# A change to a kernel

A Trainium2 kernel in Tile. Each change is traced through the code before it is run; then its result is given, and at the end why.

## The inputs

From the reference program:

~~~python
kernel_name = 'mk_conv_seq_d4_conv_nchw192_4d2840'
~~~

The reference program's inputs, by name, type and shape:

~~~text
x: float32 [4, 192, 64, 64]
L0_conv_gamma1: float32 [192]
L0_conv_beta1: float32 [192]
L0_conv_gamma2: float32 [192]
L0_conv_beta2: float32 [192]
L0_conv_temperature: float32 [6, 1, 1]
L0_conv_w_qkv: float32 [576, 192]
L0_conv_w_proj: float32 [192, 192]
L0_conv_w_p: float32 [18, 192, 3, 3]
L0_conv_b_p: float32 [18]
L0_conv_w_d: float32 [192, 192, 3, 3]
L0_conv_w_fc1: float32 [192, 768]
L0_conv_b_fc1: float32 [768]
L0_conv_w_fc2: float32 [768, 192]
L0_conv_b_fc2: float32 [192]
L1_conv_g_w: float32 [96, 192]
L1_conv_g_b: float32 [96]
L1_conv_theta_w: float32 [96, 192]
L1_conv_theta_b: float32 [96]
L1_conv_phi_w: float32 [96, 192]
L1_conv_phi_b: float32 [96]
L1_conv_W_w: float32 [192, 96]
L1_conv_W_b: float32 [192]
L2_conv_n1g: float32 [192]
L2_conv_n1b: float32 [192]
L2_conv_qkv_w: float32 [576, 192]
L2_conv_qkv_b: float32 [576]
L2_conv_temp: float32 [6, 1, 1]
L2_conv_rpb: float32 [225, 6]
L2_conv_proj_w: float32 [192, 192]
L2_conv_proj_b: float32 [192]
L2_conv_hft_w: float32 [192, 1, 3, 3]
L2_conv_hft_b: float32 [192]
L2_conv_n2g: float32 [192]
L2_conv_n2b: float32 [192]
L2_conv_fc1_w: float32 [768, 192]
L2_conv_fc1_b: float32 [768]
L2_conv_sgn_g: float32 [384]
L2_conv_sgn_b: float32 [384]
L2_conv_sg_w: float32 [384, 1, 3, 3]
L2_conv_sg_b: float32 [384]
L2_conv_fc2_w: float32 [192, 384]
L2_conv_fc2_b: float32 [192]
L3_conv_w1: float32 [48, 192]
L3_conv_gamma: float32 [48]
L3_conv_beta: float32 [48]
L3_conv_running_mean: float32 [48]
L3_conv_running_var: float32 [48]
L3_conv_w2: float32 [1728, 48]
L3_conv_b2: float32 [1728]
L3_conv_bias: float32 [192]
~~~

## The kernel

This version passes the check below. Parts that the changes do not touch are left out, as marked.

~~~python
from contextlib import ExitStack
import numpy as np
import concourse.bass as bass
import concourse.tile as tile
from concourse import mybir
from concourse.masks import make_identity
from concourse._compat import with_exitstack
F32 = mybir.dt.float32
I32 = mybir.dt.int32
AF = mybir.ActivationFunctionType
ALU = mybir.AluOpType
AX = mybir.AxisListType
PSUM = bass.MemoryType.PSUM
DRAM = bass.MemoryType.DRAM
# ... lines 15 to 22 stand in the diff
NT = 33
XNW = WP * WP + 4
MID = WP + 1
TROWS = 35 * 128
RING = 11
GATHER_STEPS = NT * 9 + 12
TAPS = [(0, 1), (2, 3), (4, 5), (6, 7), (8,)]
QN, G, EXTRA = 256, 4, 2
NQ, NG = HW // QN, HW // 128 // G
WS, STRIDE, PAD = 8, 6, 3
NWIN = 11
SW = STRIDE * NWIN + 2
WG = 4
_V96 = [
    ("l0_g1", 1), ("l0_b1", 1), ("l0_g2", 1), ("l0_b2", 1), ("l0_bfc2", 1), ("l0_temp", 1),
# ... lines 38 to 48 left out
def conv_seq_kernel(ctx: ExitStack, tc: tile.TileContext, a, out: bass.AP):
# ... lines 50 to 54 left out
    stats = ctx.enter_context(pool_of(name="stats", bufs=2))
    dram = ctx.enter_context(pool_of(name="tables", bufs=1, space=DRAM))
    def const(shape, name):
        return wpool.tile(shape, F32, tag=name, name=name)
    def load(name, shape, src):
        t = const(shape, name)
        nc.sync.dma_start(out=t, in_=src)
        return t
    n96 = sum(2 * n for _, n in _V96) + len(_V96_ONE)
    v96 = load("v96", [P, n96], a["v96"])
    V = {}
    at = 0
    for name, n in _V96:
        V[name] = v96[:, at : at + 2 * n].rearrange("p (k n) -> p k n", k=2)
        at += 2 * n
    for name in _V96_ONE:
        V[name] = v96[:, at : at + 1]
        at += 1
    def halves(name, pool=None):
        return halves_of(name, a[name].rearrange("(k p) n -> p k n", p=P), pool or wpool)
    def halves_of(name, src, pool):
        t = pool.tile(list(src.shape), F32, tag=name, name=name)
        nc.sync.dma_start(out=t, in_=src)
        return t
    def thick(name, m, pool):
        t = pool.tile([128, m, a[name].shape[1]], F32, tag=name, name=name)
        nc.sync.dma_start(out=t, in_=a[name].rearrange("(m p) n -> p m n", p=128))
        return t
    ident = const([128, 128], "ident")
# ... lines 84 to 89 stand in the diff
    nc.gpsimd.memset(ones, 1.0)
    spread = const([128, 4, 128], "spread")
    nc.gpsimd.memset(spread, 0.0)
    for j in range(4):
        nc.gpsimd.memset(spread[32 * j : 32 * j + 1, j, :], 1.0)
    eps = const([128, 1], "eps")
    nc.gpsimd.memset(eps, 1e-5)
    headmask = const([P, P], "headmask")
    nc.gpsimd.memset(headmask, NEG)
# ... lines 99 to 106 stand in the diff
        t = const(list(src.shape), name)
# ... lines 108 to 114 stand in the diff
        for name, m, n in _V128:
            V[name] = v128[:, at : at + m * n].rearrange("p (m n) -> p m n", m=m)
            at += m * n
        yield
        thetaT, phiT, gT = (late(n, a[n].rearrange("(k p) n -> p k n", p=P)) for n in ("thetaT", "phiT", "gT"))
        wW = late("wW", a["wW"])
        yield
        qkvT = const([P + 1, 2, 3 * C], "qkvT")
        in_turn(nc.sync.dma_start(out=qkvT[:P], in_=a["qkvT"].rearrange("(k p) n -> p k n", p=P)))
        in_turn(nc.sync.dma_start(out=qkvT[P : P + 1, 1, :], in_=a["qkvb"]))
        yield
        def folded(name, gamma, beta, bias_):
            n = a[name].shape[1]
            to = dram.tile([P, 2, n], F32, tag=f"scaled_{name}", name=f"scaled_{name}")
            b2 = const([128, n // 128], f"bias_{name}")
            with pool_of(name="fold", bufs=1) as fp, pool_of(name="foldps", bufs=1, space=PSUM) as pp:
                w = fp.tile([P, 2, n], F32, tag="w", name=f"w_{name}")
                in_turn(nc.sync.dma_start(out=w, in_=a[name].rearrange("(k p) n -> p k n", p=P)))
                p = pp.tile([128, n // 128], F32, tag="p", name=f"p_{name}")
                for m in range(n // 128):
                    for k in range(2):
                        nc.tensor.matmul(
                            p[:, m : m + 1], lhsT=w[:, k, bass.ts(m, 128)], rhs=beta[:, k], start=k == 0, stop=k == 1
                        )
                nc.vector.tensor_tensor(b2, p, bias_.rearrange("p m n -> p (m n)"), ALU.add)
                for k in range(2):
                    nc.vector.tensor_scalar_mul(w[:, k, :], w[:, k, :], gamma[:, k])
# ... lines 142 to 147 stand in the diff
        yield
        with pool_of(name="foldq", bufs=1, space=PSUM) as pp:
            p = pp.tile([128, 2, 512], F32, tag="p", name="p_qkv")
            n = 3 * C // 2
            for u in range(2):
                for k in range(2):
                    nc.tensor.matmul(
                        p[P : P + 1, u, 0:n], lhsT=V["l2_n1b"][:, k], rhs=qkvT[:P, k, bass.ts(u, n)], start=k == 0, stop=k == 1
                    )
            row = qkvT[P : P + 1, 1, :].rearrange("p (u n) -> p u n", u=2)
            nc.vector.tensor_tensor(row, row, p[P : P + 1, :, 0:n], ALU.add)
            for k in range(2):
                nc.vector.tensor_scalar_mul(qkvT[:P, k, :], qkvT[:P, k, :], V["l2_n1g"][:, k])
        yield
        outb = const([P, 2], "outb")
        with pool_of(name="outb", bufs=1, space=PSUM) as pp:
            p = pp.tile([P, 2], F32, tag="outb", name="pob")
            for h in range(2):
                nc.tensor.matmul(p[:, h : h + 1], lhsT=wW[:, bass.ts(h, P)], rhs=V["l1_gb"], start=True, stop=True)
            nc.vector.tensor_tensor(outb, p, V["l1_Wb"].rearrange("p k n -> p (k n)"), ALU.add)
        yield
        bias = const([128, 3, 2, WS * WS], "bias")
        N1 = 2 * WS - 1
        with pool_of(name="rpb", bufs=1) as rp:
            shifted = rp.tile([WS, HEADS, N1 * N1], F32, tag="shifted", name="shifted")
            n = N1 * N1 - WS + 1
            for iy in range(WS):
                in_turn(nc.sync.dma_start(
# ... lines 176 to 178 left out
            for e in range(HEADS):
                for ix in range(WS):
                    rows = shifted[:, e, :].rearrange("p (r c) -> p r c", c=N1)[:, WS - 1 - ix : 2 * WS - 1 - ix, 0:WS]
                    in_turn(nc.sync.dma_start(out=bias[WS * ix : WS * ix + WS, e % 3, e // 3, :], in_=rows))
                yield
        in_turn(nc.sync.dma_start(out=bias[64:128], in_=bias[0:64]))
        v48 = late("v48", a["v48"])
        yield
        headsel = const([128, 2, P], "headsel")
        nc.gpsimd.memset(headsel, 0.0)
        for h in range(2):
            for e in range(3):
                row = P + 2 * e + h
                in_turn(nc.sync.dma_start(out=headsel[row : row + 1, h, bass.ts(e, 32)], in_=ones[0:1, 0:32]))
        yield
        sel6 = const([128, 32], "sel6")
        for c in range(0, 32, HEADS):
            n = min(HEADS, 32 - c)
            in_turn(nc.sync.dma_start(out=sel6[P : P + HEADS, c : c + n], in_=ident[0:HEADS, 0:n]))
    def diagonals(name, w, m, taps, pool):
        p = w.shape[0]
        t = pool.tile([p, m, len(taps), p], F32, tag=f"diag_{name}", name=f"diag_{name}")
        for k in range(m):
            for j, tap in enumerate(taps):
# ... lines 203 to 205 left out
    with pool_of(name="zero", bufs=1) as zp:
        zero = zp.tile([128, 4 * C], F32, tag="zero", name="zero")
        nc.gpsimd.memset(zero, 0.0)
        for i in range(2):
            t = dram.tile([TROWS, 4 * C], F32, tag=f"table{i}", name=f"table{i}")
            first, last = 2 * WP + 2, WP + 1 + NT * 128
            nc.sync.dma_start(out=t[0:128], in_=zero)
            nc.sync.dma_start(out=t[128:first], in_=zero[: first - 128])
# ... lines 214 to 221 stand in the diff
            for j in range(4):
                nc.tensor.matmul(
                    pv[32 * j : 32 * j + 32, :], lhsT=mean[:, 0:32], rhs=sq[:, k, bass.ts(j, n // 4)],
                    start=k == 0, stop=k == m - 1,
                )
    def spread_quarters(r, n, p, ps, name):
        pb = ps.tile([128, 512], F32, tag="n", name=f"pb_{name}")[:p, :n]
        for j in range(4):
            nc.tensor.matmul(pb[:, bass.ts(j, n // 4)], lhsT=spread[:, j, :p], rhs=r, start=True, stop=True)
        return pb
    MEAN, DIFFERENCE, SQUARE, VARIANCE, INVERSE = range(5)
    def layer_norm_steps(src, n, dst, sb, ps, name, affine=None, rows=None, tag="v", bufs=2, own=""):
        pm = ps.tile([128, 512], F32, tag="n", name=f"pm_{name}")[:P, :n]
        for k in range(2):
            nc.tensor.matmul(pm, lhsT=mean192, rhs=src[:, k, :], start=k == 0, stop=k == 1)
        yield MEAN
        d = sb.tile([P, 2, 512], F32, tag=f"ln_d{own}", name=f"d_{name}", bufs=bufs)[:, :, :n]
        dst = d if dst is None else dst
        nc.vector.tensor_tensor(d, src, pm.unsqueeze(1).to_broadcast([P, 2, n]), ALU.subtract)
        yield DIFFERENCE
        sq = sb.tile([P, 2, 512], F32, tag=f"ln_sq{own}", name=f"sq_{name}")[:, :, :n]
        nc.scalar.activation(sq, d, AF.Square)
        yield SQUARE
        pv = ps.tile([128, 512], F32, tag=tag, name=f"pv_{name}", bufs=1)[:, 0 : n // 4]
        variances(pv, sq, mean192)
        r = sb.tile([128, 128], F32, tag="ln_r", name=f"r_{name}", bufs=2)[:, 0 : n // 4]
        nc.scalar.activation(r, pv, AF.Sqrt, bias=eps)
        yield VARIANCE
        nc.vector.reciprocal(r, r)
        yield INVERSE
        pb = spread_quarters(r, n, P, ps, name)
        for k in range(2):
            of, to, r = d[:, k, :], dst[:, k] if rows else dst[:, k, :], pb
            if rows:
                of, r = (t.rearrange("p (r c) -> p r c", r=rows) for t in (of, r))
            if affine is None:
                nc.vector.tensor_tensor(to, of, r, ALU.mult)
            else:
                nc.vector.tensor_tensor(of, of, r, ALU.mult)
                nc.scalar.activation(to, of, AF.Identity, bias=affine[1][:, k], scale=affine[0][:, k])
        return dst
# ... lines 263 to 270 left out
    def layer_norm(*args, **kw):
        return links(layer_norm_steps(*args, **kw))
    def given(b):
        return a["x"][b].rearrange("(k p) h w -> p k (h w)", p=P)
    def offsets(b, pool, kept=None, woven=False):
# ... lines 276 to 279 left out
        xn = big.tile([P, 2, XNW], F32, tag="x", name=f"xn_{b}")
        xnv = xn[:, :, 0 : WP * WP].rearrange("p k (r c) -> p k r c", r=WP)
        for k in range(2):
            nc.gpsimd.memset(xn[:, k, 0:MID], 0.0)
            nc.gpsimd.memset(xn[:, k, 65 * WP : XNW], 0.0)
            nc.gpsimd.memset(
                xn[:, k, 2 * WP - 1 : 65 * WP - 1].rearrange("p (r c) -> p r c", c=WP)[:, :, 0:2], 0.0
            )
            nc.gpsimd.memset(xnv[:, k, 64, 65:66], 0.0)
        with ExitStack() as s:
# ... lines 290 to 292 left out
            for i in range(NCH):
                xi = sb.tile([P, 2, CN], F32, tag="xi", name=f"xi_{b}_{i}", bufs=2)
                nc.sync.dma_start(out=xi, in_=given(b)[:, :, bass.ts(i, CN)])
                layer_norm(
                    xi, CN, xnv[:, :, 1 + 8 * i : 9 + 8 * i, 1:65], sb, ps, f"l0_{b}_{i}",
                    affine=(V["l0_g1"], V["l0_b1"]), rows=8,
# ... lines 299 to 312 left out
            def write_table():
                for g in range(NT // G):
# ... lines 315 to 318 left out
                    for j in range(G):
                        t0 = (g * G + j) * 128 + MID
                        pt = ps.tile([128, C], F32, tag="tr", name=f"pt_{b}_{g}_{j}")
                        for k in range(2):
                            nc.tensor.transpose(pt[:, bass.ts(k, P)], xn[:, k, t0 : t0 + 128], ident[:P, :P])
                        nc.scalar.copy(tt[:, j, :], pt)
                    for q in range(4):
                        e = g * G * 128 + (2 - q // 2) * WP + 2 - q % 2
# ... lines 327 to 331 left out
                nc.sync.dma_start(out=xn_drams[b % 2], in_=xn)
# ... lines 333 to 374 left out
    def gather(b, s, at, m2, kept=None):
# ... lines 376 to 378 left out
        sb = s.enter_context(pool_of(name="l0b", bufs=3))
        ps = s.enter_context(pool_of(name="l0bps", bufs=1, space=PSUM))
# ... lines 381 to 383 left out
        for taps in TAPS:
            if taps == TAPS[1]:
                wkT, wvT, wv, wprojT = (halves(n, keep) for n in ("wkT", "wvT", "wv", "wprojT"))
# ... lines 387 to 399 left out
            for t in range(NT):
# ... lines 401 to 412 left out
                for j, tap in enumerate(taps):
# ... lines 414 to 419 left out
                    row = sb.tile([128, 2, C], F32, tag="row", name=f"row_{b}_{t}_{tap}")
                    nc.scalar.activation(row, gt[:, :, 0, :], AF.Copy, scale=pos[:, t, 9 + tap : 10 + tap])
                    nc.vector.scalar_tensor_tensor(
                        row, gt[:, :, 1, :], fr[:, t, 9 + tap : 10 + tap], row, ALU.mult, ALU.add
                    )
                    nc.scalar.activation(xo[:, j, :], row[:, 0, :], AF.Copy, scale=pos[:, t, tap : tap + 1])
                    nc.vector.scalar_tensor_tensor(
                        xo[:, j, :], row[:, 1, :], fr[:, t, tap : tap + 1], xo[:, j, :], ALU.mult, ALU.add
# ... lines 428 to 430 left out
                for m in range(3):
                    nc.tensor.matmul(
                        acc[m // 2][:, bass.ts(m % 2, C)], lhsT=xo.rearrange("p j c -> p (j c)")[:, bass.ts(m, 128)],
                        rhs=tt, start=t == 0 and m % 2 == 0, stop=t == NT - 1, skip_group_check=True,
# ... lines 435 to 437 left out
            nc.scalar.copy(hs[:, m : m + 2, :], acc[0][:, 0 : 2 * C].rearrange("p (j c) -> p j c", c=C))
            nc.scalar.copy(hs[:, m + 2, :], acc[1][:, 0:C])
        att = keep.tile([P, 2, P], F32, name=f"att_{b}", tag="att")
        sb = s.enter_context(pool_of(name="l0c", bufs=1))
        pg = ps.tile([128, 512], F32, tag="h0", name=f"pg_{b}")[:P, 0 : 2 * C].rearrange("p (k o) -> p k o", k=2)
        for c in range(2):
            for m in range(14):
                rows = slice(0, 128 if m < 13 else 64)
                nc.tensor.matmul(
                    pg[:, c, :], lhsT=hs[rows, m, bass.ts(c, P)], rhs=wd[rows, m, :], start=m == 0 and c == 0,
                    stop=m == 13, skip_group_check=True,
                )
            yield
        ts = sb.tile([P, 2, C], F32, tag="ts", name=f"ts_{b}")
        nc.vector.tensor_copy(ts, pg)
        yield
        pa = ps.tile([128, 512], F32, tag="h1", name=f"pa_{b}")[:P, 0:C].rearrange("p (o d) -> p o d", o=2)
# ... lines 455 to 460 left out
        sq = hs[:P, 0:4, :].rearrange("p (k m) c -> p k m c", k=2)
        for c in range(2):
            pu = ps.tile([128, 512], F32, tag=f"h{c}", name=f"pu_{b}_{c}")[:P, 0 : 2 * C].rearrange("p (m c) -> p m c", m=2)
            for m, (w, split) in enumerate(((wkT, wk_long), (wvT, wv_long))):
# ... lines 465 to 467 left out
                nc.vector.tensor_tensor(sq[:, c, m, :], pu[:, m, :], w[:, c, :], ALU.mult)
            yield
        pn = ps.tile([128, 512], F32, tag="h0", name=f"pn_{b}")[:P, 0:C]
        pv = ps.tile([128, 512], F32, tag="h1", name=f"pv_{b}")[:P, 0:2]
        for c in range(2):
            nc.tensor.matmul(pn, lhsT=ones[:P, :P], rhs=sq[:, c, 0, :], start=c == 0, stop=c == 1)
        for h in range(2):
            for c in range(2):
                nc.tensor.matmul(
                    pv[:, h : h + 1], lhsT=sq[:, c, 1, bass.ts(h, P)], rhs=ones[:P, 0:1], start=c == 0, stop=c == 1
# ... lines 478 to 481 left out
        for r, p in ((rv, pv), (rk, pn)):
            nc.vector.tensor_scalar_max(r, p, 0.0)
            nc.scalar.activation(r, r, AF.Sqrt)
            nc.vector.tensor_scalar_max(r, r, 1e-12)
            nc.vector.reciprocal(r, r)
        yield
        nc.vector.tensor_tensor(att, att, rk.rearrange("p (k d) -> p k d", k=2), ALU.mult)
        mx = sb.tile([P, 2], F32, name=f"mx_{b}", tag="mx")
        den = sb.tile([P, 2], F32, name=f"den_{b}", tag="den")
        wc = hs[:P, 4:6, :]
        for h in range(2):
            nc.vector.scalar_tensor_tensor(
                att[:, h, :], att[:, h, :], V["l0_temp"][:, h], headmask, ALU.mult, ALU.add
            )
            nc.vector.tensor_reduce(mx[:, h : h + 1], att[:, h, :], AX.X, ALU.max, negate=True)
            nc.scalar.activation(
                att[:, h, :], att[:, h, :], AF.Exp, bias=mx[:, h : h + 1], accum_out=den[:, h : h + 1]
            )
        yield
        nc.vector.reciprocal(den, den)
        for h in range(2):
            nc.vector.tensor_scalar_mul(att[:, h, :], att[:, h, :], den[:, h : h + 1])
            pw = ps.tile([128, 512], F32, tag=f"h{h}", name=f"pw_{b}_{h}")[:P, 0:C]
# ... lines 505 to 541 stand in the diff
        load_normalized(0)
        attend(0)
        hn = norm(0)
        load(1)
        yield
        for i in range(NCH):
# ... lines 548 to 578 stand in the diff
    def keys(b, ph, gx, sb, ps):
        nc.gpsimd.memset(gx[:, :, P : P + 1], 1.0)
        for i in range(NCH):
            cols = bass.ts(i, CN)
            x = sb.tile([P, 2, CN], F32, tag="x", name=f"xk_{b}_{i}")
            nc.sync.dma_start(out=x, in_=x_drams[b % 2][:, :, cols])
            p = ps.tile([128, CN], F32, tag="k", name=f"tp_{b}_{i}")[:P]
            for k in range(2):
                nc.tensor.matmul(p, lhsT=phiT[:, k, :], rhs=x[:, k, :], start=k == 0, stop=k == 1)
            nc.scalar.activation(ph[:, cols], p, AF.Identity, bias=V["l1_phib"])
            p = ps.tile([128, CN], F32, tag="k", name=f"g_{b}_{i}")[:, : 4 * P].rearrange("p (j c) -> p j c", j=4)
            for j in range(4):
                for k in range(2):
                    nc.tensor.matmul(
                        p[:, j, :], lhsT=x[:, k, bass.ts(j, 128)], rhs=gT[:, k, :], start=k == 0, stop=k == 1
# ... lines 594 to 596 left out
    def layer1(b, kv, beside):
        ph, gx = kv
        with ExitStack() as s:
# ... lines 600 to 614 left out
            xs, ths, tops = {}, {}, {}
            def slot(i, g):
                return slots[(i * NG + g) % len(slots)]
            def load(i):
                x = xs[i] = sb.tile([P, 2, QN], F32, tag="x", name=f"xc_{b}_{i}", bufs=4)
                nc.sync.dma_start(out=x, in_=x_drams[b % 2][:, :, bass.ts(i, QN)])
                p = ps1.tile([P, QN], F32, tag="a", name=f"th_{b}_{i}")
                for k in range(2):
                    nc.tensor.matmul(p, lhsT=thetaT[:, k, :], rhs=x[:, k, :], start=k == 0, stop=k == 1)
                ths[i] = sb.tile([P, QN], F32, tag="th", name=f"ths_{b}_{i}")
                nc.scalar.activation(ths[i], p, AF.Identity, bias=V["l1_thetab"])
            def score(i, g):
# ... lines 627 to 629 left out
                to = slot(i, g)
                nc.scalar.copy(to, p)
                if g == 1:
                    tops[i] = sb.tile([128, G, QN], F32, tag="top", name=f"top_{b}_{i}")
                    nc.vector.tensor_tensor(tops[i], slot(i, 0), to, ALU.max)
                elif g > 1:
                    nc.vector.tensor_tensor(tops[i], tops[i], to, ALU.max)
            def negated_max(i):
# ... lines 638 to 652 left out
                nc.scalar.copy(mb, pb.rearrange("p j n -> p (j n)"))
                return mb
            def finish(i, y):
                rd = sb.tile([P + 1, QN], F32, tag="rd", name=f"rd_{b}_{i}")
                nc.vector.reciprocal(rd[P : P + 1, :], y[P : P + 1, :])
                pd = ps1.tile([P, QN], F32, tag="a", name=f"pd_{b}_{i}")
                nc.tensor.matmul(pd, lhsT=ones[P : P + 1, :P], rhs=rd[P : P + 1, :], start=True, stop=True)
                nc.vector.tensor_tensor(y[:P], y[:P], pd, ALU.mult)
                x = xs.pop(i)
                for h in range(2):
                    p = ps1.tile([P, QN], F32, tag="a", name=f"wy_{b}_{i}_{h}")
                    nc.tensor.matmul(p, lhsT=wW[:, bass.ts(h, P)], rhs=y[:P], start=True, stop=True)
                    nc.vector.scalar_tensor_tensor(x[:, h, :], p, outb[:, h : h + 1], x[:, h, :], ALU.add, ALU.add)
                nc.sync.dma_start(out=x_drams[b % 2][:, :, bass.ts(i, QN)], in_=x)
# ... lines 667 to 677 left out
            for k in range(NQ * NG):
# ... lines 679 to 682 left out
                nc.vector.tensor_tensor(ex, ex, mbs[i].unsqueeze(1).to_broadcast([128, G, QN]), ALU.add)
# ... lines 684 to 700 left out
    def windows(b, oi, load_image):
        inside = slice(PAD, PAD + W)
        with ExitStack() as s:
# ... lines 704 to 708 left out
            for j in range(2):
                xs = s1.tile([P + 1, 2, WS, SW], F32, tag=f"xs{j}", name=f"xs{j}_{b}")
# ... lines 711 to 720 left out
            given, norms, xws, qws = {}, {}, {}, {}
# ... lines 722 to 725 left out
            def load(wr):
                r0, r1, at = new_rows(wr)
                t = given[wr] = sb.tile([P, 2, 512], F32, tag="xr", name=f"xr_{b}_{wr}")[:, :, 0 : (r1 - r0) * W]
                nc.sync.dma_start(out=t, in_=x_drams[b % 2][:, :, at * W : (at + r1 - r0) * W])
            def norm(wr, upto=None):
                r0, r1, _ = new_rows(wr)
                if wr not in norms:
                    norms[wr] = layer_norm_steps(
                        given.pop(wr), (r1 - r0) * W, sets[wr % 2][0][:P, :, r0:r1, inside], s1, ps, f"l2n1_{b}_{wr}",
                        rows=r1 - r0, tag="n", bufs=1,
                    )
                links(norms[wr], upto)
            def shared(wr, i):
                to, of = sets[wr % 2][i], sets[1 - wr % 2][i]
# ... lines 740 to 746 left out
            def project_rows(wr, h):
                xs, qs, ks = sets[wr % 2]
                r0, r1, _ = new_rows(wr)
                rows, n = slice(r0, r1), (r1 - r0) * W
# ... lines 751 to 774 left out
            def scores(wr, g):
                qw, ks = qws[wr], sets[wr % 2][2]
                p = ps.tile([128, 3, 512], F32, tag="s", name=f"s_{b}_{wr}_{g}")
                for w in range(WG):
                    of = min(WG * g + w, NWIN - 1)
                    for h in range(2):
                        for e in range(3):
                            rows = slice(32 * e, 32 * e + 32)
                            at = 128 * (w // 2) + 64 * h
# ... lines 784 to 802 left out
                sums = sb.tile([128, WG // 2, HEADS], F32, tag="sums", name=f"es_{b}_{wr}_{g}")
# ... lines 804 to 809 left out
            def turned(wr, g, pair, given):
# ... lines 811 to 813 left out
                pv = ps2.tile([128, 512], F32, tag="a", name=f"v_{b}_{wr}_{g}_{pair}")
# ... lines 815 to 829 left out
            def outputs(wr, pair, wins, v, et, sums):
                if wins[0] == 0:
                    pos[wr] = ps.tile([128, 2, WS, W], F32, tag="o", name=f"o_{b}_{wr}")
                for i, w in enumerate(wins):
# ... lines 834 to 836 left out
                    to = pos[wr][:, :, :, c0 + d0 : c0 + d1]
                    for e in range(3):
                        for h in range(2):
                            rows = slice(64 * h, 64 * h + 64)
# ... lines 841 to 845 left out
                    nc.tensor.matmul(
                        to[P : P + HEADS, 0], lhsT=sums[:, pair, :], rhs=pixels, start=first, stop=last,
                        skip_group_check=True,
                    )
            def collect(wr):
# ... lines 851 to 855 left out
                if wr > 0:
                    prev = ots.pop(wr - 1)
                    for of in ((slice(0, P + HEADS), 0), (slice(0, P), 1)):
                        to = ot[of + (slice(0, WS - STRIDE),)]
# ... lines 860 to 865 left out
            def inverses(wr):
                d0, d1, n, _ = ended(wr)
                q = n // 4
                of = ots[wr][P : P + HEADS, 0, d0:d1, :].rearrange("p r c -> p (r c)")
# ... lines 870 to 876 left out
            def finish(wr, h):
                d0, d1, n, at = ended(wr)
# ... lines 879 to 944 left out
        tiles = {}
# ... lines 946 to 960 left out
    def depthwise(strip, w, k, diag, taps, acc, ps, name):
        parts = strip.shape[0]
        def src(tap):
            return strip[:, k, tap // 3 : tap // 3 + 8, tap % 3 : tap % 3 + W]
        to = acc.rearrange("p (r c) -> p r c", c=W)
# ... lines 966 to 979 left out
    def project(b, x, oi, ps, taps, ahead):
        with ExitStack() as s:
# ... lines 982 to 987 left out
            def first(i):
# ... lines 989 to 1018 left out
                for k in range(2):
# ... lines 1020 to 1022 left out
                    for e in range(2):
                        to = t[:, k, 1 + e : 9 : 2, 1 : W + 1].rearrange("p r (c f) -> p r c f", f=2)
# ... lines 1025 to 1044 left out
    def mlp(b, x, sums, sb, ps, taps, hn):
        with ExitStack() as s:
# ... lines 1047 to 1050 left out
            z1s, z2s, norms, hns, ends = {}, {}, {}, {}, []
# ... lines 1052 to 1054 left out
            def widen(i, ms):
                if ms[0] == 3:
                    z1s[i] = s1.tile([128, 3, CN], F32, tag="z1", name=f"z1_{b}_{i}", bufs=3)
                    z2s[i] = s1.tile([128, 3, CN], F32, tag="z2", name=f"z2_{b}_{i}", bufs=2)
                for m in ms:
                    p = ps.tile([128, CN], F32, tag="h", name=f"h2_{b}_{i}_{m}")
                    for k in range(2):
                        nc.tensor.matmul(
                            p, lhsT=fc1b[:, k, bass.ts(m, 128)], rhs=hns[i][:, k, :], start=k == 0, stop=k == 1
                        )
                    nc.scalar.activation(
                        (z1s if m < 3 else z2s)[i][:, m % 3, :], p, AF.Gelu, bias=fc1b_bias[:, m : m + 1]
                    )
# ... lines 1068 to 1074 left out
            def gate_square(i):
                sq = sqs[i] = s1.tile([128, 3, CN], F32, tag="zsq", name=f"zsq_{b}_{i}")
                nc.scalar.activation(sq, z2s[i], AF.Square)
            def gate_variance(i):
                pv = ps.tile([128, 512], F32, tag="n", name=f"pvz_{b}_{i}")[:, 0:128]
# ... lines 1080 to 1082 left out
            def gate_scale(i):
# ... lines 1084 to 1087 left out
                for m in range(3):
                    nc.scalar.activation(
                        t[:, m, 1:9, 1 : W + 1], z2[:, m, :].rearrange("p (r c) -> p r c", c=W), AF.Identity,
                        bias=V["l2_sgnb"][:, m], scale=V["l2_sgng"][:, m],
# ... lines 1092 to 1098 left out
            def narrow(i):
                z1 = z1s.pop(i)
                for h in range(2):
                    p = ps.tile([128, CN], F32, tag="h", name=f"f2_{b}_{i}_{h}")[:P]
                    for m in range(3):
                        nc.tensor.matmul(p, lhsT=fc2b[:, m, bass.ts(h, P)], rhs=z1[:, m, :], start=m == 0, stop=m == 2)
                    ends.append((i, h, p))
            def end():
                while ends:
                    i, h, p = ends.pop(0)
                    to = x[:, h, bass.ts(i, CN)]
# ... lines 1110 to 1159 left out
    def layer3(b, x, sums, ps, alone):
        with ExitStack() as s:
# ... lines 1162 to 1167 left out
            nc.vector.tensor_reduce(mean, sums, AX.X, ALU.add)
            nc.vector.tensor_scalar_mul(mean, mean, 1.0 / HW)
            p = ps.tile([128, CN], F32, tag="h", name=f"pt_{b}")[:48, 0:1]
            for k in range(2):
                nc.tensor.matmul(p, lhsT=w1T[:, k, :], rhs=mean[:, k : k + 1], start=k == 0, stop=k == 1)
            gamma, beta, rmean, rvar = (v48[:, i : i + 1] for i in range(4))
            t = s1.tile([48, 2], F32, name=f"t_{b}", tag="t")
            nc.scalar.activation(t[:, 1:2], rvar, AF.Sqrt, bias=eps[:48])
            nc.vector.reciprocal(t[:, 1:2], t[:, 1:2])
            nc.vector.tensor_tensor(t[:, 0:1], p, rmean, ALU.subtract)
            nc.vector.tensor_scalar(t[:, 0:1], t[:, 0:1], gamma, t[:, 1:2], ALU.mult, ALU.mult)
            nc.vector.tensor_scalar(t[:, 0:1], t[:, 0:1], beta, 0.0, ALU.add, ALU.max)
            pw = ps.tile([128, CN], F32, tag="h", name=f"pw3_{b}")[:P, 0:8].rearrange("p (h t) -> p h t", h=2)
# ... lines 1181 to 1186 left out
            nc.vector.tensor_tensor(w, pw, V["l3_b2"][:, :, 0:4], ALU.add)
            xv = x.rearrange("p k (r c) -> p k r c", c=W)
# ... lines 1189 to 1197 left out
            for i in range(H // R):
                o = sb.tile([P, 2, R * W], F32, tag="o", name=f"out_{b}_{i}", bufs=3)
                ov = o.rearrange("p k (r c) -> p k r c", c=W)
                a0 = 1 if i == 0 else 0
                for k in range(2):
                    src = xv[:, k, R * i : R * i + R]
                    up = xv[:, k, R * i - 1 + a0 : R * i + R - 1]
                    if alone and (2 * i + k) % 5 in (2, 4):
                        p = ps.tile([128, CN], F32, tag="h", name=f"po3_{b}_{i}_{k}")[:P]
                        pv = p.rearrange("p (r c) -> p r c", c=W)
                        terms = [
                            (1, pv, up),
                            (0, pv[:, :, 1:W], up[:, :, 0 : W - 1]),
                            (2, pv[:, :, 0 : W - 1], up[:, :, 1:W]),
                            (3, pv[:, :, 1:W], src[:, :, 0 : W - 1]),
                        ]
                        for j, (tap, to, of) in enumerate(terms):
                            nc.tensor.matmul(
                                to, lhsT=diag[:, k, tap, :], rhs=of, start=j == 0, stop=j == 3, skip_group_check=True
                            )
                        nc.scalar.activation(o[:, k, :], p, AF.Identity, bias=V["l3_bias"][:, k])
                        continue
                    nc.scalar.activation(
                        ov[:, k, :, 1:W], src[:, :, 0 : W - 1], AF.Identity, bias=V["l3_bias"][:, k], scale=w[:, k, 3:4]
                    )
                    nc.gpsimd.tensor_copy(ov[:, k, :, 0:1], V["l3_bias"][:, k].unsqueeze(1).to_broadcast([P, R, 1]))
                    for tap, to, of in (
                        (1, ov[:, k, a0:, :], up),
                        (0, ov[:, k, a0:, 1:W], up[:, :, 0 : W - 1]),
                        (2, ov[:, k, a0:, 0 : W - 1], up[:, :, 1:W]),
                    ):
                        nc.vector.scalar_tensor_tensor(to, of, w[:, k, tap : tap + 1], to, ALU.mult, ALU.add)
                nc.sync.dma_start(out=dst[:, :, bass.ts(i, R * W)], in_=o)
                yield 0.5
    def rest(b, x, oi, sums, m2):
        with ExitStack() as s:
            alone = m2 is None
            sb = s.enter_context(pool_of(name="norms", bufs=1))
# ... lines 1236 to 1239 left out
            if not alone:
                other = mlp0(b + 1, m2, s.enter_context(pool_of(name="l0d", bufs=1)), sb, psums)
            credit = 0.0
            def main():
                hn = []
                def ahead():
                    hn.append(layer_norm(x[:, :, bass.ts(0, CN)], CN, None, sb, psums, f"l2n2_{b}_0"))
                yield from project(b, x, oi.pop(), psums, HFT_PE if alone else (), ahead)
                yield from mlp(b, x, sums, sb, psums, GATE_PE if alone else (), hn)
# ... lines 1249 to 1256 left out
    def weave(b, at, m2):
        def begin(s):
            parts = gather(b, s, at, m2)
            done = 0
            def go(step):
                nonlocal done
                upto = GATHER_STEPS + 1 if step is None else GATHER_STEPS * step // (NQ * NG)
                while done < upto:
                    done += 1
                    next(parts, None)
            return go
        return begin
    class Psums:
        def __init__(self, pools):
            self.pools = pools
        def tile(self, *args, tag, **kw):
            return self.pools[tag].tile(*args, tag=tag, **kw)
    begun, at_second = ExitStack(), None
# ... lines 1275 to 1281 stand in the diff
        for k, _ in enumerate(gather(0, s, at, m2, kept)):
            if k < 20 or not beside:
                continue
            if len(beside) == 2 and k % 4 == 0 or len(beside) == 1 and k % 13 == 0:
                try:
                    next(beside[0])
                except StopIteration as end:
                    at_second = end.value
                    beside.pop(0)
        assert not beside
    with ExitStack() as s:
        sb, pool = (s.enter_context(pool_of(name=n, bufs=1)) for n in ("norms0", "l0d0"))
        ps = s.enter_context(pool_of(name="l0dps", bufs=2, space=PSUM))
        wide = s.enter_context(pool_of(name="l0dps2", bufs=5, space=PSUM))
        for _ in mlp0(0, m2, pool, sb, Psums({"n": ps, "v": ps, "h": wide})):
            pass
    for b in range(B):
        with ExitStack() as s:
            sb = s.enter_context(pool_of(name="l1x", bufs=1))
            ph = sb.tile([P, HW], F32, name=f"ph_{b}", tag="ph")
# ... lines 1302 to 1308 stand in the diff
                    s2.enter_context(pool_of(name="l1kps", bufs=2, space=PSUM)),
                )
                if 0 < b < B - 1:
                    parts = offsets(b + 1, sb)
                    for _ in range(NCH):
                        next(parts)
                        next(making, None)
                    at = links(parts)
                for _ in making:
                    pass
            if b + 1 < B:
                beside = weave(b + 1, at, m2)
            layer1(b, (ph, gx), beside)
        begun.close()
        sums = stats.tile([P, 2, NCH], F32, tag="sums", name=f"sums_{b}")
        x = big.tile([P, 2, HW], F32, tag="x", name=f"x_{b}")
        def load_image():
            for q in range(NCH):
                nc.sync.dma_start(out=x[:, :, bass.ts(q, CN)], in_=x_drams[b % 2][:, :, bass.ts(q, CN)])
        oi = big.tile([P, 2, HW], F32, tag="x", name=f"oi_{b}")
# ... lines 1329 to 1331 left out
        rest(b, x, held, sums, m2)
# ... lines 1333 to 1336 left out
def _arrays(i):
    T = lambda v: np.ascontiguousarray(v.T)
    vec = {
        "l0_g1": i["L0_conv_gamma1"], "l0_b1": i["L0_conv_beta1"], "l0_g2": i["L0_conv_gamma2"],
        "l0_b2": i["L0_conv_beta2"], "l0_bfc2": i["L0_conv_b_fc2"],
# ... lines 1342 to 1352 left out
    v96 = [_halves(vec[n]) for n, _ in _V96] + [vec[n].reshape(P, 1) for n in _V96_ONE]
# ... lines 1354 to 1356 left out
    p0 = np.concatenate(
        [(p // WP + 1)[:, :, None] + tap // 3 - 1, (p % WP + 1)[:, :, None] + tap % 3 - 1], axis=2
    ).astype(np.float32)
    qkv = i["L0_conv_w_qkv"]
    return {
        "x": i["x"],
        "v96": np.concatenate(v96, axis=1),
# ... lines 1364 to 1368 left out
        "wkT": T(qkv[C : 2 * C]), "wvT": T(qkv[2 * C :]), "wv": qkv[2 * C :],
        "wprojT": T(i["L0_conv_w_proj"]), "fc1": i["L0_conv_w_fc1"], "fc2": i["L0_conv_w_fc2"],
        "thetaT": T(i["L1_conv_theta_w"]), "phiT": T(i["L1_conv_phi_w"]), "gT": T(i["L1_conv_g_w"]),
        "wW": T(i["L1_conv_W_w"]),
        "qkvT": T(i["L2_conv_qkv_w"]), "qkvb": i["L2_conv_qkv_b"].reshape(1, 3 * C),
# ... lines 1374 to 1376 left out
        "v48": np.stack(
# ... lines 1378 to 1380 left out
def kernel(**inputs):
# ... lines 1382 to 1390 left out
    out = nc.dram_tensor("out_0_dram", (B, C, H, W), F32, kind="ExternalOutput").ap()
# ... lines 1392 to 1395 left out
~~~

## The check

Each version is built for the chip and then run in the instruction-level simulator with its race detector on. The run must end, and the outputs must be finite and agree with the reference within bounds. A version can fail by a data race, a semaphore race, a deadlock, NaN or inf, wrong values, a read of memory that it has not written, or a refusal by the build. The simulator fills memory that was never written with NaN and refuses most reads of bytes that still belong to an earlier tile. Tile gives a tile its slot at its first write; tiles of one tag take their slots in the order in which the code first writes them, while other ready work may be reordered; a deadlock over slots is found when the kernel is built.

## Change 1, to the kernel above

~~~diff
--- before.py
+++ after.py
@@ -15,8 +15,10 @@
 B, C, H, W = 4, 192, 64, 64
 HW = H * W
 P = 96
+M, Q = 128, 64
 NCH = 8
 CN = HW // NCH
+HN = CN // 2
 HEADS = 6
 NEG = -1.0e30
 WP = 66
@@ -84,6 +86,11 @@
     make_identity(nc, ident)
     mean192 = const([P, P], "mean192")
     nc.gpsimd.memset(mean192, 1.0 / C)
+    mean_all = const([M, 3, M], "mean_all")
+    nc.gpsimd.memset(mean_all[:, 0, :], 1.0 / C)
+    nc.gpsimd.memset(mean_all[:, 1:3, :], 0.0)
+    for q in range(2):
+        nc.gpsimd.memset(mean_all[Q * q : Q * q + Q, 1 + q, :], 1.0 / C)
     mean384 = const([128, 128], "mean384")
     nc.gpsimd.memset(mean384, 1.0 / (2 * C))
     ones = const([128, 128], "ones")
@@ -99,8 +106,8 @@
     for i in range(3):
         nc.gpsimd.memset(headmask[32 * i : 32 * i + 32, 32 * i : 32 * i + 32], 0.0)
     (
-        thetaT, phiT, gT, wW, qkvT, bias, v48, headsel, sel6, fc1_dram, fc1_bias, fc1b_dram, fc1b_bias, outb,
-    ) = (None for _ in range(14))
+        thetaT, phiT, gT, wW, qkvT, bias, v48, headsel, sel6, fc1_dram, fc1_bias, fc1b_dram, fc1b_bias, outb, bfc2,
+    ) = (None for _ in range(15))
     def in_turn(dma):
         tc.keep_in_program_order(dma)
     def late(name, src):
@@ -108,7 +115,7 @@
         in_turn(nc.sync.dma_start(out=t, in_=src))
         return t
     def constants():
-        nonlocal thetaT, phiT, gT, wW, qkvT, bias, v48, headsel, sel6, fc1_dram, fc1_bias, fc1b_dram, fc1b_bias, outb
+        nonlocal thetaT, phiT, gT, wW, qkvT, bias, v48, headsel, sel6, fc1_dram, fc1_bias, fc1b_dram, fc1b_bias, outb, bfc2
         n128 = sum(m * n for _, m, n in _V128)
         v128 = late("v128", a["v128"])
         at = 0
@@ -142,6 +149,11 @@
                 in_turn(nc.sync.dma_start(out=to, in_=w))
             return to, b2
         yield
+        bfc2 = const([M, 2], "bfc2")
+        at = 2 * sum(n for _, n in _V96[: [name for name, _ in _V96].index("l0_bfc2")])
+        for k, rows, to, of in ((0, P, 0, 0), (0, M - P, P, 1), (1, Q, 0, 1), (1, Q, Q, 1)):
+            c = M - P if k == 1 else 0
+            in_turn(nc.sync.dma_start(out=bfc2[to : to + rows, k : k + 1], in_=a["v96"][c : c + rows, at + of : at + of + 1]))
         fc1_dram, fc1_bias = folded("fc1", V["l0_g2"], V["l0_b2"], V["l0_bfc1"])
         yield
         fc1b_dram, fc1b_bias = folded("fc1T", V["l2_n2g"], V["l2_n2b"], V["l2_fc1b"])
@@ -214,8 +226,9 @@
             nc.sync.dma_start(out=t[last : last + 128], in_=zero)
             nc.sync.dma_start(out=t[last + 128 : TROWS], in_=zero[: TROWS - last - 128])
             tables.append(t)
-    xn_drams = [dram.tile([P, 2, XNW], F32, tag=f"xnd{i}", name=f"xnd{i}") for i in range(2)]
-    x_drams = [dram.tile([P, 2, HW], F32, tag=f"xd{i}", name=f"xd{i}") for i in range(2)]
+    xn_flat = [dram.tile([C, XNW], F32, tag=f"xnd{i}", name=f"xnd{i}") for i in range(2)]
+    x_flat = [dram.tile([C, HW], F32, tag=f"xd{i}", name=f"xd{i}") for i in range(2)]
+    xn_drams, x_drams = ([t.rearrange("(k p) n -> p k n", p=P) for t in ts] for ts in (xn_flat, x_flat))
     def variances(pv, sq, mean):
         m, n = sq.shape[1:]
         for k in range(m):
@@ -505,37 +518,104 @@
             nc.tensor.matmul(pw, lhsT=att[:, h, :], rhs=wprojT[:, h, :], start=True, stop=True)
             nc.vector.tensor_scalar_mul(wc[:, h, :], pw, rv[:, h : h + 1])
             yield
-        for k in range(2):
-            pm = ps.tile([128, 512], F32, tag=f"h{k}", name=f"pm2_{b}_{k}")[:P, 0:C]
+        pm = ps.tile([128, 512], F32, tag="h0", name=f"pm2_{b}_0")[:, 0:C]
+        for h in range(2):
+            nc.tensor.matmul(pm, lhsT=wv[:, h, 0:M], rhs=wc[:, h, :], start=h == 0, stop=h == 1)
+        nc.scalar.copy(m2[:, 0:C], pm)
+        nc.gpsimd.memset(m2[:, C:], 0.0)
+        yield
+        pm = ps.tile([128, 512], F32, tag="h1", name=f"pm2_{b}_1")[:, 0:C]
+        for q in range(2):
             for h in range(2):
                 nc.tensor.matmul(
-                    pm, lhsT=wv[:, h, bass.ts(k, P)], rhs=wc[:, h, :], start=h == 0, stop=h == 1
+                    pm[Q * q : Q * q + Q], lhsT=wv[:, h, M:C], rhs=wc[:, h, :], start=h == 0, stop=h == 1
                 )
-            nc.scalar.copy(m2[:, k, :], pm)
-            yield
+        for q in range(2):
+            rows = slice(Q * q, Q * q + Q)
+            nc.scalar.copy(m2[rows, C + M * q : C + M * q + M], pm[rows, 0:M])
+            nc.scalar.copy(m2[rows, C + 2 * M + Q * q : C + 2 * M + Q * q + Q], pm[rows, M:C])
+        yield
     def mlp0(b, m2, pool, sb, ps):
-        fc1, fc2 = halves_of("fc1", fc1_dram, pool), thick("fc2", 6, pool)
+        fc2 = thick("fc2", 6, pool)
+        fc1 = pool.tile([M, 2, 4 * C], F32, tag="fc1", name=f"fc1_{b}")
+        nc.sync.dma_start(out=fc1[0:P, 0, :], in_=fc1_dram[:, 0, :])
+        nc.sync.dma_start(out=fc1[P:M, 0, :], in_=fc1_dram[0 : M - P, 1, :])
+        for q in range(2):
+            nc.sync.dma_start(out=fc1[Q * q : Q * q + Q, 1, :], in_=fc1_dram[M - P :, 1, :])
         xs, xns, norms = {}, {}, {}
+        def parts(sb, at, dram, to):
+            yield sb[:, 0 : 2 * at], dram[0:M, to : to + 2 * at]
+            for q in range(2):
+                yield sb[Q * q : Q * q + Q, 2 * at :], dram[M:C, to + at * q : to + at * q + at]
         def load(i):
-            x = xs[i] = pool.tile([P, 2, CN], F32, tag="x", name=f"xa_{b}_{i}", bufs=2)
-            nc.sync.dma_start(out=x, in_=given(b)[:, :, bass.ts(i, CN)])
+            x = xs[i] = pool.tile([M, 3 * HN], F32, tag="x", name=f"xa_{b}_{i}", bufs=2)
+            for to, of in parts(x, HN, a["x"][b].rearrange("c h w -> c (h w)"), CN * i):
+                nc.sync.dma_start(out=to, in_=of)
         def load_normalized(i):
-            xn = xns[i] = pool.tile([P, 2, 8, WP], F32, tag="xn", name=f"xb_{b}_{i}")
-            r = (1 + 8 * i) * WP
-            nc.sync.dma_start(out=xn.rearrange("p k r c -> p k (r c)"), in_=xn_drams[b % 2][:, :, r : r + 8 * WP])
+            xn = xns[i] = pool.tile([M, 12, WP], F32, tag="xn", name=f"xb_{b}_{i}")
+            for to, of in parts(xn.rearrange("p r c -> p (r c)"), 4 * WP, xn_flat[b % 2], (1 + 8 * i) * WP):
+                nc.sync.dma_start(out=to, in_=of)
         def attend(i):
             x, xn = xs[i], xns.pop(i)
-            for h in range(2):
-                p = ps.tile([128, CN], F32, tag="h", name=f"o_{b}_{i}_{h}")[:P]
-                for k in range(2):
-                    nc.tensor.matmul(
-                        p.rearrange("p (r c) -> p r c", c=W), lhsT=m2[:, k, bass.ts(h, P)], rhs=xn[:, k, :, 1:65],
-                        start=k == 0, stop=k == 1,
-                    )
-                nc.vector.tensor_tensor(x[:, h, :], x[:, h, :], p, ALU.add)
+            p = ps.tile([128, CN], F32, tag="h", name=f"o_{b}_{i}_0")
+            nc.tensor.matmul(
+                p.rearrange("p (r c) -> p r c", c=W), lhsT=m2[:, 0:M], rhs=xn[:, 0:8, 1:65], start=True, stop=False,
+                skip_group_check=True,
+            )
+            for q in range(2):
+                nc.tensor.matmul(
+                    p[:, bass.ts(q, HN)].rearrange("p (r c) -> p r c", c=W), lhsT=m2[:, C + M * q : C + M * q + M],
+                    rhs=xn[:, 8:12, 1:65], start=False, stop=True, skip_group_check=True,
+                )
+            nc.vector.tensor_tensor(x[:, 0:CN], x[:, 0:CN], p, ALU.add)
+            p = ps.tile([128, CN], F32, tag="h", name=f"o_{b}_{i}_1")[:, 0:HN]
+            for q in range(2):
+                nc.tensor.matmul(
+                    p[Q * q : Q * q + Q].rearrange("p (r c) -> p r c", c=W), lhsT=m2[:, M:C], rhs=xn[:, 4 * q : 4 * q + 4, 1:65],
+                    start=True, stop=False, skip_group_check=True,
+                )
+            nc.tensor.matmul(
+                p.rearrange("p (r c) -> p r c", c=W), lhsT=m2[:, C + 2 * M :], rhs=xn[:, 8:12, 1:65], start=False, stop=True,
+                skip_group_check=True,
+            )
+            nc.vector.tensor_tensor(x[:, CN:], x[:, CN:], p, ALU.add)
             if i + 1 < NCH:
                 load_normalized(i + 1)
-            norms[i] = layer_norm_steps(x, CN, None, sb, ps, f"l0m_{b}_{i}", own="0")
+            norms[i] = norm_steps(x, i)
+        def over(d, of, p, op):
+            nc.vector.tensor_tensor(d[:, 0:CN], of[:, 0:CN], p, op)
+            for q in range(2):
+                rows = slice(Q * q, Q * q + Q)
+                nc.vector.tensor_tensor(d[rows, CN:], of[rows, CN:], p[rows, bass.ts(q, HN)], op)
+        def norm_steps(x, i):
+            pm = ps.tile([128, CN], F32, tag="n", name=f"pm_l0m_{b}_{i}")
+            nc.tensor.matmul(pm, lhsT=mean_all[:, 0, :], rhs=x[:, 0:CN], start=True, stop=False, skip_group_check=True)
+            for q in range(2):
+                nc.tensor.matmul(
+                    pm[:, bass.ts(q, HN)], lhsT=mean_all[:, 1 + q, :], rhs=x[:, CN:], start=False, stop=True,
+                    skip_group_check=True,
+                )
+            yield MEAN
+            d = sb.tile([M, 3 * HN], F32, tag="wide_d", name=f"d_l0m_{b}_{i}", bufs=2)
+            over(d, x, pm, ALU.subtract)
+            yield DIFFERENCE
+            sq = sb.tile([M, 3 * HN], F32, tag="wide_sq", name=f"sq_l0m_{b}_{i}")
+            nc.scalar.activation(sq, d, AF.Square)
+            yield SQUARE
+            pv = ps.tile([128, CN], F32, tag="v", name=f"pv_l0m_{b}_{i}", bufs=1)[:, 0:128]
+            for j in range(4):
+                to = pv[32 * j : 32 * j + 32, :]
+                nc.tensor.matmul(to, lhsT=mean_all[:, 0, 0:32], rhs=sq[:, bass.ts(j, 128)], start=True, stop=False)
+            for j in range(4):
+                to, at = pv[32 * j : 32 * j + 32, :], CN + 128 * (j % 2)
+                nc.tensor.matmul(to, lhsT=mean_all[:, 1 + j // 2, 0:32], rhs=sq[:, at : at + 128], start=False, stop=True)
+            r = sb.tile([128, 128], F32, tag="ln_r", name=f"r_l0m_{b}_{i}", bufs=2)
+            nc.scalar.activation(r, pv, AF.Sqrt, bias=eps)
+            yield VARIANCE
+            nc.vector.reciprocal(r, r)
+            yield INVERSE
+            over(d, d, spread_quarters(r, CN, M, ps, f"l0m_{b}_{i}"), ALU.mult)
+            return d
         def norm(i, upto=None):
             return links(norms[i], upto) if i < NCH else None
         load(0)
@@ -548,31 +628,54 @@
             x = xs.pop(i)
             gl = pool.tile([128, 6, CN], F32, tag="gl", name=f"gl_{b}_{i}")
             def widen(ms):
-                for m in ms:
-                    p = ps.tile([128, CN], F32, tag="h", name=f"h_{b}_{i}_{m}")
-                    for k in range(2):
-                        nc.tensor.matmul(p, lhsT=fc1[:, k, bass.ts(m, 128)], rhs=hn[:, k, :], start=k == 0, stop=k == 1)
-                    nc.scalar.activation(gl[:, m, :], p, AF.Gelu, bias=fc1_bias[:, m : m + 1])
-            def narrow(h):
-                p = ps.tile([128, CN], F32, tag="h", name=f"o2_{b}_{i}_{h}")[:P]
+                banks = [ps.tile([128, 2, HN], F32, tag="h", name=f"h_{b}_{i}_{ms[0]}_{q}") for q in range(2)]
+                for j, m in enumerate(ms):
+                    for q in range(2):
+                        nc.tensor.matmul(
+                            banks[q][:, j, :], lhsT=fc1[:, 0, bass.ts(m, 128)], rhs=hn[:, bass.ts(q, HN)], start=j == 0,
+                            stop=False, skip_group_check=True,
+                        )
+                for j, m in enumerate(ms):
+                    for q in range(2):
+                        rows = slice(Q * q, Q * q + Q)
+                        nc.tensor.matmul(
+                            banks[q][:, j, :], lhsT=fc1[rows, 1, bass.ts(m, 128)], rhs=hn[rows, CN:], start=False, stop=True,
+                            skip_group_check=True,
+                        )
+                for j, m in enumerate(ms):
+                    for q in range(2):
+                        nc.scalar.activation(
+                            gl[:, m, bass.ts(q, HN)], banks[q][:, j, :], AF.Gelu, bias=fc1_bias[:, m : m + 1]
+                        )
+            def narrow(k):
+                p = ps.tile([128, CN], F32, tag="h", name=f"o2_{b}_{i}_{k}")[:, 0 : HN if k else CN]
                 for m in range(6):
-                    nc.tensor.matmul(p, lhsT=fc2[:, m, bass.ts(h, P)], rhs=gl[:, m, :], start=m == 0, stop=m == 5)
-                nc.vector.scalar_tensor_tensor(x[:, h, :], p, V["l0_bfc2"][:, h], x[:, h, :], ALU.add, ALU.add)
+                    if k == 0:
+                        nc.tensor.matmul(p, lhsT=fc2[:, m, 0:M], rhs=gl[:, m, :], start=m == 0, stop=m == 5)
+                        continue
+                    for q in range(2):
+                        nc.tensor.matmul(
+                            p[Q * q : Q * q + Q], lhsT=fc2[:, m, M:C], rhs=gl[:, m, bass.ts(q, HN)], start=m == 0, stop=m == 5
+                        )
+                to = x[:, CN:] if k else x[:, 0:CN]
+                nc.vector.scalar_tensor_tensor(to, p, bfc2[:, k : k + 1], to, ALU.add, ALU.add)
             if i + 1 < NCH:
                 attend(i + 1)
-            widen(range(3))
+            widen((0, 1))
             yield
             norm(i + 1, MEAN)
-            widen(range(3, 6))
+            widen((2, 3))
             norm(i + 1, SQUARE)
             yield
+            widen((4, 5))
             norm(i + 1, VARIANCE)
-            narrow(0)
+            narrow(1)
             norm(i + 1, INVERSE)
             yield
             hn = norm(i + 1)
-            narrow(1)
-            nc.sync.dma_start(out=x_drams[b % 2][:, :, bass.ts(i, CN)], in_=x)
+            narrow(0)
+            for of, to in parts(x, HN, x_flat[b % 2], CN * i):
+                nc.sync.dma_start(out=to, in_=of)
             if i + 2 < NCH:
                 load(i + 2)
             yield
@@ -1275,7 +1378,7 @@
     second = begun.enter_context(pool_of(name="l0second", bufs=1))
     with ExitStack() as s:
         sb = s.enter_context(pool_of(name="l0first", bufs=1))
-        m2 = stats.tile([P, 2, C], F32, tag="m2", name="m2_0")
+        m2 = stats.tile([M, C + 3 * M], F32, tag="m2", name="m2_0")
         kept = sb.tile([128, NT, C], F32, tag="kept", name="kept")
         at = links(offsets(0, sb, kept))
         beside = [constants(), offsets(1, second, woven=True)]
@@ -1302,7 +1405,7 @@
             gx = sb.tile([128, HW // 128, P + 1], F32, name=f"gx_{b}", tag="gx")
             beside, m2, at = None, None, at_second
             if b + 1 < B:
-                m2 = stats.tile([P, 2, C], F32, tag="m2", name=f"m2_{b + 1}")
+                m2 = stats.tile([M, C + 3 * M], F32, tag="m2", name=f"m2_{b + 1}")
             with ExitStack() as s2:
                 making = keys(
                     b, ph, gx, s2.enter_context(pool_of(name="l1k", bufs=2)),
~~~

### Trace

1. The hunks, in order.
- Constants: M=128, Q=64, HN=256.
- New `mean_all` [128,3,128], GpSimd memsets.
- New `bfc2` [128,2], four DMAs from `a["v96"]`.
- `xn_flat` [192,XNW] and `x_flat` [192,HW] in DRAM; the old names become views.
- End of `gather`: `m2` refilled through PSUM tags h0, h1.
- `mlp0`: channels 0-127 at full width, channels 128-191 stacked by pixel half; new `fc1`, `parts`, `attend`, `over`, `norm_steps`; tags x, xn, wide_d, wide_sq, ln_r; PSUM h, n, v.
- `widen` takes two h banks per call, three calls; `narrow(1)` comes before `narrow(0)`; three stores.
- `m2` becomes [128,576], twice.

2. `mean_all`: plane 0 is 1/C on 128 rows. Planes 1 and 2 are zeroed, then rows 0-63 of plane 1 and rows 64-127 of plane 2 are set. The overlapping memsets touch the same partitions, and Tile tracks the rewrite.

3. `bfc2`. `at = 2*4 = 8`; column 8 holds channels 0-95 and column 9 channels 96-191.
- (0,96,0,0): rows 0-95 from column 8.
- (0,32,96,1): c=0, column 9 rows 0-31, channels 96-127, to rows 96-127.
- k=1: c=32, column 9 rows 32-95, channels 128-191, to rows 0-63 and 64-127.
All 256 elements are written. Each side is a column with one element per row; whether the builder accepts that form is not printed. `assert not beside` ends `constants()` before `mlp0(0)`, so the nonlocal is set.

4. DRAM views. `(k p) n -> p k n` puts channel k*96+p at flat row k*96+p. `write_table` stores `xn` whole through the view, so `xn_flat` rows 0-191 are written before `load_normalized`.

5. `m2`. Columns 0:192 are input channels 0-127 by all outputs, from `wv[:, h, 0:M]`. `memset(m2[:, C:], 0.0)` clears 192:576. For q=0, rows 0-63 get columns 192:320 and 448:512; for q=1, rows 64-127 get 320:448 and 512:576. So 448:576 is block diagonal. In h1 the q=0 group writes quadrants 0-1 and q=1 quadrants 2-3. The Trainium skill, PSUM — Partial Sum Buffer, states that a starting matmul clears bits over the whole bank only on the quadrants it writes, so the groups are independent.

6. `fc1`: `fc1_dram[:,0]` gives channels 0-95, `[0:32,1]` channels 96-127, `[32:,1]` channels 128-191 twice. Both planes are full.

7. `parts`. For `load`, at=256: i=0 reads pixels 0:512 for rows 0-127, then 0:256 and 256:512 for rows 128-191; i=7 ends at 4096. For `load_normalized`, at=264: tile width 12*66=792=528+264; i=7 starts at 57*66=3762 and ends at 4290, under XNW=4360. Tile rows 8:12 hold image rows 0-3 on partitions 0-63 and rows 4-7 on 64-127.

8. `attend`, first bank. The start matmul writes all 512 columns on 128 partitions and sets all bits. The q matmuls add `m2[:,192+128q : 320+128q]` against `xn[:,8:12,1:65]`, whose other half meets zero rows; that half is loaded finite data. Second bank: q=0 starts partitions 0-63 with pixel rows 0:4, q=1 starts 64-127 with rows 4:8, and the block-diagonal matmul adds onto set bits in columns 0:256. The result matches the layout of `x[:, CN:]`.

9. `norm_steps`, mean: same pattern, total weight 1/192 over 128+64 channels, on all 128 partitions. `over` reads `p[rows, ts(q,HN)]`: one PSUM input, and both operands start at partition 64q. For the multiply, `d` is input and output on identical bytes.

10. Variance. Four groups j start in four different quadrants of one bank, then each accumulates once. For j=0: plane 1, `at`=512; j=1: plane 1, 640; j=2: plane 2, 512; j=3: plane 2, 640. Pixels 128j:128j+128 sit in half j//2 at offset 128*(j%2), which agrees. Is leaving out `skip_group_check` a refusal? Each group has one start and one stop on an identical region, and the hardware rule of step 5 is kept. The tail of `variances` issues `k` outside and `j` inside without the flag, the same interleave, and `narrow(1)` has this form too. The check itself is not printed. `r` has 128 partitions written, and `spread_quarters(..., M, ...)` slices `spread[:, j, :128]`, in range.

11. `widen`. For ms=(0,1): bank q, j=0 starts and clears the bank's bits, then sets columns 0:256. j=1 has `start=False` on columns 256:512, finds the bits clear and overwrites. The second loop adds onto both. These K=64 matmuls use row tiles 0 (q=0) and 64 (q=1), which may overlap in time; they go to `banks[0]` and `banks[1]`, two live tiles of 2 KiB each, so separate banks. Could the full-row matmul and the 64-row one collide in one bank? The Trainium skill, PSUM — Partial Sum Buffer, names the collision for different row tiles of one tiling mode; bank 0 sees only row tile 0 of the 64-row mode and bank 1 only row tile 64. The six m values times two halves fill `gl`.

12. Slots of tag h. Does holding two banks deadlock? First writes go bank 0, bank 1, and both release after ScalarE's Gelu, which waits only on matmuls issued before any later h tile. Two slots suffice; the first call has `bufs=5`. The pools in `rest` (lines 1236-1239) are left out. Interleaved main-line tiles such as those in `ends` could hold h slots across a yield, with consumers traced later in `end()`. The old `widen` needed one free slot and the new one needs two. With the count unseen, this stays a risk and not a finding.

13. Other tags. `pm` (n) is made at MEAN and released at DIFFERENCE, within `norm(i+1, SQUARE)`, as before. `wide_d` has two slots: d(i) is read through `widen((4,5))`, d(i+1) is written before it into the second slot, and d(i+2) comes a trip later. `wide_sq` is read at VARIANCE before the next is made. `x` has two slots: `load(i+2)` follows the three stores of x(i). `gl` has one slot, read by both `narrow` calls before the next trip writes it.

14. `narrow`. k=1: two groups on partitions 0-63 and 64-127, each started at m=0, reading `gl[:, m, ts(q,HN)]`; bias `bfc2[:,1:2]` fits. k=0 fills 128 by 512. The stores swap `of, to` correctly: the first yielded item is SBUF, the source.

15. Space per partition. Old ln_d0 (2×4096) and ln_sq0 (4096) become 2×3072 and 3072, down 3072 bytes. `x` goes from 2×4096 to 2×3072; `xn` from 4224 to 3168; `fc1` stays 6144. Growth: `mean_all` 1536, `m2` 2×(2304−1536)=1536, `bfc2` a pad. The growth of about 3.1 KiB is permanent and also applies in phases without `mlp0`; the total cannot be formed.

16. Weighing. Index, accumulation and first-read traces all close. No fault is certain. The remaining possibilities, ranked: a build refusal (about 3.1 KiB more SBUF, the column DMAs of `bfc2`), then a slot deadlock on h in `rest`, then a bank conflict. The riskiest new access is the pair of 64-row matmuls in `widen`, closed by `banks = [ps.tile([128, 2, HN], ...) for q in range(2)]`. The version is expected to pass.

Verdict before the run: it passes the check (chance of passing: 66 in 100).

### Result

The version passed the check. It also gave the right result on a Trainium2 chip.

## Why change 1 passed

A near version failed with a data race:

~~~text
PsumBankConflict: PSUM bank conflict (core 0): PE WRITE(h_0_0_0_4975) and the earlier PE WRITE(h_0_0_0_4975) both use PSUM bank 5, partitions 0-31, and nothing orders them: the earlier instruction is PE instruction #1381 and engine PE is only synchronized with PE instructions through #1376. PSUM collision: two Tensor Engine matmuls from different row tiles (stationary operands at SBUF partitions 0 and 64, tiling mode 64x128) write the same PSUM bank quadrant (partitions 0-127 and 0-127) without ordering. The PE array runs different row tiles of one tiling mode concurrently; on trn2 this is NRT error 1004 (PSUM_COLLISION) at 4 or more fp32 columns per matmul and silently wrong sums at 1-2 col [cut]
~~~

From that version to this one (the hunks that bear on the fault; one other is left out):

~~~diff
--- before.py
+++ after.py
@@ -629,18 +629,23 @@
             gl = pool.tile([128, 6, CN], F32, tag="gl", name=f"gl_{b}_{i}")
             def widen(ms):
-                banks = {}
-                for m in ms:
-                    banks[m] = ps.tile([128, CN], F32, tag="h", name=f"h_{b}_{i}_{m}")
-                    nc.tensor.matmul(
-                        banks[m], lhsT=fc1[:, 0, bass.ts(m, 128)], rhs=hn[:, 0:CN], start=True, stop=False, skip_group_check=True
-                    )
-                for m, q in zip((0, 1, 2, 0, 1, 2), (0, 1, 0, 1, 0, 1)):
-                    rows = slice(Q * q, Q * q + Q)
-                    nc.tensor.matmul(
-                        banks[ms[m]][:, bass.ts(q, HN)], lhsT=fc1[rows, 1, bass.ts(ms[m], 128)], rhs=hn[rows, CN:],
-                        start=False, stop=True, skip_group_check=True,
-                    )
-                for m in ms:
-                    nc.scalar.activation(gl[:, m, :], banks[m], AF.Gelu, bias=fc1_bias[:, m : m + 1])
+                banks = [ps.tile([128, 2, HN], F32, tag="h", name=f"h_{b}_{i}_{ms[0]}_{q}") for q in range(2)]
+                for j, m in enumerate(ms):
+                    for q in range(2):
+                        nc.tensor.matmul(
+                            banks[q][:, j, :], lhsT=fc1[:, 0, bass.ts(m, 128)], rhs=hn[:, bass.ts(q, HN)], start=j == 0,
+                            stop=False, skip_group_check=True,
+                        )
+                for j, m in enumerate(ms):
+                    for q in range(2):
+                        rows = slice(Q * q, Q * q + Q)
+                        nc.tensor.matmul(
+                            banks[q][:, j, :], lhsT=fc1[rows, 1, bass.ts(m, 128)], rhs=hn[rows, CN:], start=False, stop=True,
+                            skip_group_check=True,
+                        )
+                for j, m in enumerate(ms):
+                    for q in range(2):
+                        nc.scalar.activation(
+                            gl[:, m, bass.ts(q, HN)], banks[q][:, j, :], AF.Gelu, bias=fc1_bias[:, m : m + 1]
+                        )
             def narrow(k):
                 p = ps.tile([128, CN], F32, tag="h", name=f"o2_{b}_{i}_{k}")[:, 0 : HN if k else CN]
~~~

The riskiest place is the second loop of `widen`. Its K=64 matmuls take `lhsT=fc1[rows, 1, bass.ts(m, 128)]` with `rows` starting at partition 0 for q=0 and at partition 64 for q=1, so they run on two different row tiles. The Trainium skill, PSUM — Partial Sum Buffer, states that two TensorE writes from different row tiles of one tiling mode into one bank and quadrant collide. The message states the same rule.

The near version kept one tile per `m`, `banks[m]`, and wrote `banks[ms[m]][:, bass.ts(q, HN)]` in the order `zip((0, 1, 2, 0, 1, 2), (0, 1, 0, 1, 0, 1))`. The first tile therefore received q=0 and, three matmuls later, q=1. Both write 128 partitions of that tile, in disjoint columns. The message names `h_0_0_0_4975` twice, bank 5, with stationary operands at partitions 0 and 64; these two matmuls are the only 64-row writes to that tile, so they are the pair.

This version splits the banks by `q`: `banks = [ps.tile([128, 2, HN], F32, tag="h", ...) for q in range(2)]`. Each tile is 2 × 256 fp32, one full bank, and `banks[q][:, j, :]` receives 64-row writes only from row tile `Q * q`. `start=j == 0` gives each bank a single clearing matmul, so j=1 overwrites its columns and the second loop accumulates onto set bits.

The trace in hindsight. Step 11 decided it: the two 64-row tiles write separate banks, and step 16 named that line as the closing one.

The result settles the open doubts: two live h slots cause no deadlock in `rest` (step 12), the added SBUF fits (step 15), the build accepts the column DMAs of `bfc2` (step 3), and the run in the simulator accepts the groups without `skip_group_check` (step 10).

Steps 12 and 15 rested on left-out pools. Step 4 rested on left-out lines for when `write_table` runs; its store `nc.sync.dma_start(out=xn_drams[b % 2], in_=xn)` is printed. Step 10 leaned partly on the form of `variances` for an unprinted check.

To carry over. When a change splits a contraction into matmuls whose operands start at partitions 0 and 64, list for each PSUM tile which row tiles write it. Disjoint columns of one bank do not separate two row tiles; a tile for each row tile does.
